# A change to a kernel

A Trainium2 kernel in raw Bass. Each change is traced through the code before it is run; then its result is given, and at the end why.

## The inputs

The reference program's inputs, by name, type and shape:

~~~text
x: float32 [6250, 128]
src: int32 [106250]
dst: int32 [106250]
edge_weight: float32 [106250]
L0_gnn_W1l: float32 [128, 128]
L0_gnn_b1l: float32 [128]
L0_gnn_W1r: float32 [128, 128]
L0_gnn_W2l: float32 [128, 128]
L0_gnn_b2l: float32 [128]
L0_gnn_W2r: float32 [128, 128]
L1_gnn_W_conv: float32 [128, 64]
L1_gnn_b_conv: float32 [64]
L1_gnn_W_lin: float32 [64, 128]
L1_gnn_b_lin: float32 [128]
L2_gnn_W1: float32 [128, 128]
L2_gnn_b1: float32 [128]
L2_gnn_W2: float32 [128, 128]
L2_gnn_b2: float32 [128]
L3_gnn_batch_ptr: int32 [11]
L3_gnn_W: float32 [3, 4, 128, 128]
L3_gnn_bias: float32 [3, 128]
L3_gnn_gamma: float32 [3, 128]
L3_gnn_beta: float32 [3, 128]
~~~

## The kernel

This version passes the check below. Parts that the changes do not touch are left out, as marked.

~~~python
import concourse.bass as bass
from concourse import mybir
from contextlib import ExitStack
import itertools
F32 = mybir.dt.float32
I32 = mybir.dt.int32
BF16 = mybir.dt.bfloat16
ALU = mybir.AluOpType
ACT = mybir.ActivationFunctionType
P = 128
N, D, E = 6250, 128, 106250
D1 = 64
TILES = -(-N // P)
LAST = N - (TILES - 1) * P
CHUNKS = 832
# ... lines 16 to 21 left out
RING = 64
SUB = 8
BATCH = 4
BODY = 16
GT = 7
# ... lines 27 to 29 left out
HOPS = 3
LAYERS = 3
LINKS = 16
STAGES = 5
assert RING >= AHEAD + 32 and RING >= NQ + TILES - 1 and STEPS % BODY == 0
assert CHUNKS % RING == 0 and TILES % GT == 0
CHP = 36
STP = CHP
# ... lines 38 to 51 stand in the diff
NEAR = 40
# ... lines 53 to 60 stand in the diff
        self.sparse, self.dense, self.lead, self.trail = sparse, dense, lead, trail
        self.ns = sum(sparse)
        assert self.ns + sum(dense) == TILES and not any(w % 2 for w in sparse)
        self.starts = [sum(dense[:k]) for k in range(len(dense) + 1)]
        self.pairs = self.ns // 2
        self.batches = self.pairs * STP // HB
        self.mm = sum(dense) * TILES
        self.beats = self.mm // 11
        order = [(-(-sum(dense[:k + 1]) * TILES * self.beats // self.mm) - 1, 0, self.ns + self.starts[k], w, k)
                 for k, w in enumerate(dense)]
        order += [(self.beat_of(sum(sparse[:q + 1]) // 2 * STP // HB - 1), 1, sum(sparse[:q]), w, q)
                  for q, w in enumerate(sparse)]
        self.order = sorted(order)
        self.ng = len(order)
        self.rank = {(o[1], o[4]): r for r, o in enumerate(self.order)}
        self.turns = [self.order[0][0] + 1]
        for o in self.order[1:-1]:
            self.turns.append(max(o[0] + 1, self.turns[-1] + gap))
        self.turns.append(max(self.order[-1][0] + 1, self.turns[-1] + last))
        self.zeros = 7 * (len(dense) - 1) + -(-TILES // (28 if dense[-1] == 1 else 7))
        self.zeros_short = 4 * len(dense)
    def place_of(self, m):
        k = sum(self.starts[i] * TILES <= m for i in range(1, len(self.dense)))
        return k, m - self.starts[k] * TILES
    def beat_of(self, batch):
# ... lines 86 to 93 stand in the diff
            q += 1
        return q
# ... lines 96 to 102 stand in the diff
NC = len(CUTS) - 1
AHEAD_OF_ROWS = 90
class Lanes:
    def __init__(self, chunk0, chunk1, lo, hi):
        self.edge0, self.lane, self.lo, self.hi = chunk0 * P, chunk1 - chunk0, lo, hi
        self.width = NEAR + self.lane + NEAR + 1
# ... lines 109 to 115 stand in the diff
GROUP0 = [sum(p.ng for p in SPLITS[:a]) for a in range(STG + 1)]
BATCH0 = [sum(p.batches for p in SPLITS[:a]) for a in range(STG + 1)]
PAIR0 = [sum(p.pairs for p in SPLITS[:a]) for a in range(STG + 1)]
BEAT0 = [sum(p.beats for p in SPLITS[:a]) for a in range(STG + 1)]
UNIT0 = [sum(len(SPLITS[i].dense) * FROM[i].ng for i in range(a)) for a in range(STG + 1)]
DENSE = [(a, k) for a in range(STG) for k in range(len(SPLITS[a].dense))]
SPARSE = [(a, q) for a in range(STG) for q in range(len(SPLITS[a].sparse))]
DENSE_AT = {g: i for i, g in enumerate(DENSE)}
SPARSE_AT = {g: i for i, g in enumerate(SPARSE)}
MOST = max(p.pairs for p in SPLITS)
NS = TILES - 1
RBLOCKS = -(-((TILES + 1) // 2) // RB)
WBLOCKS = -(-MOST // RB)
WINDOW = 40
PAIRS = (TILES + 1) // 2
EDGES = E + 66 * P
# ... lines 132 to 138 stand in the diff
    m = p.beat_of(c // HB) * p.mm // p.beats
    k, m = p.place_of(min(m, p.mm - 1))
    ends = itertools.accumulate(o[3] * p.dense[k] for o in FROM[a].order)
    return k * FROM[a].ng + sum(e <= m for e in ends) - AHEAD_UNITS
def turning(beat):
    return [(a, r) for a in range(STG) if 0 <= beat - BEAT0[a] < 2 * SPLITS[a].beats
            for r in range(SPLITS[a].ng) if BEAT0[a] + SPLITS[a].turns[r] == beat]
def unit_turn(a, k, u):
    return UNIT0[a] + k * FROM[a].ng + u
def ln_turn(a, r):
    return sum(SPLITS[i].ng for i in (1, 2, 4, 7, 10) if i < a) + (r * 2 if a == STG - 1 else r)
def xo_turn(a, r):
    return sum(SPLITS[i].ng for i in (0, 1, 2, 3, 4, 7, 10) if i < a) + r
def turns_back(kind):
    return kind not in (3, 4, "hop3")
def turn_no(a, r):
    return sum(SPLITS[i].ng for i in range(a) if turns_back(KINDS[i])) + r
ROWS = ["L0_gnn_b1l", "L0_gnn_b2l", "L1_gnn_b_lin", "L2_gnn_b1", "L2_gnn_b2"]
SQUARE = ["L0_gnn_W1l", "L0_gnn_W1r", "L0_gnn_W2l", "L0_gnn_W2r"]
def program(nc, A, out):
    ctx = ExitStack()
    with ctx:
# ... lines 161 to 164 left out
        def sem(name):
            return ctx.enter_context(nc.semaphore(name))
# ... lines 167 to 183 left out
        dinv = sb("dinv", [P, 2, TILES])
        dtmp = sb("dtmp", [P, 2, TILES])
        dmask = sb("dmask", [P, 2, TILES])
        ring_f = sb("ring_f", [P, CHP, D])
# ... lines 188 to 202 left out
        f_wgt = sb("f_wgt", [P, MOST * CHP])
        f_dst = sb("f_dst", [P, TILES, SPAN])
        f_win = sb("f_win", [P, MOST, CHP])
# ... lines 206 to 220 left out
        d2sq = sb("d2sq", [P, TILES])
# ... lines 222 to 227 left out
        high_parts = [x[:, :, :].rearrange("p t d -> p (t d)").bitcast(BF16).rearrange("p (t k d) -> p t k d", k=2, d=D)
                      for x in (hcur, acc)]
        ring = rflat[:, 0:RING * D].rearrange("p (r d) -> p r d", d=D)
        tb = rflat[:, RING * D:RING * D + GT * D].rearrange("p (t d) -> p t d", d=D)
# ... lines 232 to 238 stand in the diff
        zin = zz[:, 0:2 * GT, :]
        zT = zz[:, 2 * GT:4 * GT, :]
        zflat = zz[:, :, :].rearrange("p t d -> p (t d)")
        z4 = zz[:, 0:4, :]
        zT4 = [zz[:, 4:8, :], zz[:, 8:12, :]]
        hT4 = [zz[:, 12:16, :], zz[:, 16:20, :]]
# ... lines 245 to 250 left out
        wc = sb("wc", [P, D1])
        twice = sb("twice", [P, D1])
        wlin = sb("wlin", [D1, D])
        bc = sb("bc", [D1, 1])
# ... lines 255 to 263 left out
        iota = sb("iota", [P, P])
# ... lines 265 to 286 left out
        after = [3584 + 7 * sum(p.width for p in LISTS[:i]) for i in range(NC + 1)]
# ... lines 288 to 309 left out
        t_bank = [pwide[:, 1024 + i * 512:1536 + i * 512] for i in range(2)]
        o_bank = [pwide[:, 2048 + i * 512:2560 + i * 512] for i in range(2)]
        def names(text):
            return [sem(n) for n in text.split()]
# ... lines 314 to 316 left out
        landed = [sem(f"landed{q}") for q in range(NQ)]
# ... lines 318 to 322 left out
        v_group = sem("v_group")
# ... lines 324 to 326 left out
        zeroed_counts, zeroed_weights = ([sem(f"zeroed_{m}{i}") for i in range(ZQ)] for m in ("counts", "weights"))
        back = sem("back")
        norm_rdy, norm_ps, norm_turned, narrow_ps = names("norm_rdy norm_ps norm_turned narrow_ps")
        acc_final = sem("acc_final")
        v_same, e_out, lanes_free, w_nat = names("v_same e_out lanes_free w_nat")
# ... lines 332 to 342 stand in the diff
        ACC0 = BATCH
        STEP0 = RING
        table_v = table.rearrange("(t p) d -> p t d", p=P)
        out_v = out[0:(TILES - 1) * P, :].rearrange("(t p) d -> p t d", p=P)
        class Way:
            steps = STEPS
            chunks = CHUNKS
# ... lines 350 to 385 left out
        def x_of(a):
            return hcur if a % 2 == 0 else acc
# ... lines 388 to 395 left out
        def tiles_v(a):
            return tables[a % 2].rearrange("(t p) d -> p t d", p=P)
# ... lines 398 to 405 left out
        def uses_h(kind):
            return kind in (0, 1, "hop1")
        block = ctx.enter_context(nc.Block())
        @block.sync
        def _(sp):
# ... lines 411 to 417 left out
            def lane_load(to, a, p):
                whole_ = min((E - p.edge0) // p.lane, P)
                rest, n, at = E - p.edge0 - whole_ * p.lane, NEAR + 1, NEAR + p.lane
                rows_ = a[p.edge0:p.edge0 + whole_ * p.lane].rearrange("(p t) -> p t", t=p.lane)
                sp.dma_start(to[0:whole_, NEAR:at], rows_).then_inc(lanes_in, 16)
                ahead = min(whole_ + 1, P)
                rows_ahead = a[p.edge0 - p.lane:p.edge0 + (ahead - 1) * p.lane].rearrange("(p t) -> p t", t=p.lane)
                sp.dma_start(to[0:ahead, 0:NEAR], rows_ahead[:, p.lane - NEAR:p.lane]).then_inc(lanes_in, 16)
                if whole_ == P:
                    rows_ = a[p.edge0 + p.lane:p.edge0 + (P + 1) * p.lane].rearrange("(p t) -> p t", t=p.lane)
                    sp.dma_start(to[:, at:at + n], rows_[:, 0:n]).then_inc(lanes_in, 16)
                    return
                sp.dma_start(to[0:whole_ - 1, at:at + n], rows_[1:whole_, 0:n]).then_inc(lanes_in, 16)
                last = a[E - rest:E].rearrange("(p t) -> p t", p=1)
                sp.dma_start(to[whole_ - 1:whole_, at:at + min(rest, n)], last[:, 0:min(rest, n)]).then_inc(lanes_in, 16)
                sp.dma_start(to[whole_:whole_ + 1, NEAR:NEAR + rest], last).then_inc(lanes_in, 16)
# ... lines 434 to 443 left out
            for to, a, tail in ((e_dst, d, pad_i), (e_src, s, zflat.bitcast(I32)), (e_wgt, w, zflat)):
                sp.dma_start(to[0:E].rearrange("(p e) -> p e", p=50), a.rearrange("(p e) -> p e", p=50)).then_inc(e_out, 16)
                sp.dma_start(to[E:EDGES].rearrange("(p e) -> p e", p=P), tail[:, 0:66]).then_inc(e_out, 16)
            sp.dma_start(xres[:, 0:TILES - 1, :],
                         A["x"][0:(TILES - 1) * P, :].rearrange("(t p) d -> p t d", p=P)).then_inc(in_x, 16)
            sp.dma_start(xres[0:LAST, TILES - 1, :], A["x"][(TILES - 1) * P:N, :]).then_inc(in_x, 16)
            def load_h():
                sp.dma_start(hcur[:, 0:TILES - 1, :],
                             A["x"][0:(TILES - 1) * P, :].rearrange("(t p) d -> p t d", p=P)).then_inc(in_h, 16)
                sp.dma_start(hcur[0:LAST, TILES - 1, :], A["x"][(TILES - 1) * P:N, :]).then_inc(in_h, 16)
            def fast():
                wait_zeroed(sp, zeroed_counts, ZQ, EARLY.zeros_short)
# ... lines 456 to 462 left out
                for a in range(STG):
                    m = weights if a >= STAGES else counts
                    if a == STAGES:
                        sp.wait_ge(scattered[NC], LISTS[NC].lane * 16)
                    for k, w in enumerate(SPLITS[a].dense):
                        if a == 0 and k in CUTS:
                            sp.wait_ge(scattered[CUTS.index(k)], LISTS[CUTS.index(k)].lane * 16)
                        of = m[k * P:(k + 1) * P, :].rearrange("p (b n) -> p b n", n=512)
                        for u in range(FROM[a].ng):
                            n = unit_turn(a, k, u)
                            first, nb = FROM[a].order[u][2], FROM[a].order[u][3]
                            if a == STAGES and n < UNIT0[a] + SLOTS:
                                sp.wait_ge(unit_used, UNIT0[a])
                                sp.wait_ge(batch_done, BATCH0[a])
                            elif n >= SLOTS:
                                sp.wait_ge(unit_used, n - SLOTS + 1)
                            if a == STG - 1 and k == 0 and u == SLOTS:
                                sp.dma_start(x_of(a + 1)[:, :, :], x_kept).then_inc(f_back, 16)
                            to = (room_short if a < STAGES else room)[:, n % SLOTS, 0:nb * w * P].rearrange("p (b n) -> p b n", b=nb)
                            sp.dma_start(to, of[:, first:first + nb, 0:w * P]).then_inc(unit_in[n % SLOTS], 16)
                sp.wait_ge(f_out, (LATE.ng + (LATE.dense[-1] > 1)) * 16)
            def whole(way):
# ... lines 485 to 522 left out
                sp.dma_start(out[(TILES - 1) * P:N, :], acc[0:LAST, TILES - 1, :]).then_inc(out_done, 16)
# ... lines 524 to 526 left out
        def _(pool):
            pool.iota(iota_i[:, :], pattern=[[1, P]], base=0, channel_multiplier=0).then_inc(g_const, 1)
            pool.iota(ci[:, :], pattern=[[P, CG]], base=0, channel_multiplier=1).then_inc(g_const, 1)
            pool.iota(step_i, pattern=[[1, STEPS]], base=0, channel_multiplier=0).then_inc(g_const, 1)
# ... lines 531 to 535 left out
            for c in range(CHP):
                pool.memset(lows[:, :, c:c + 1], float(LOWS[c])).then_inc(g_lows, 1)
            def scatter(which, i):
                m = (weights if which == NC else counts).rearrange("s (n a) -> (s n) a", a=1)
                pool.indirect_dma_start(
                    out=m, out_offset=bass.IndirectOffsetOnAxis(ap=lane_idx[which][:, i:i + 1], axis=0),
                    in_=lane_val[which][:, i:i + 1], in_offset=None).then_inc(scattered[which], 16)
# ... lines 543 to 556 left out
            def fast():
                for i in range(AHEAD_OF_ROWS, LISTS[0].lane):
                    scatter(0, i)
                for which in range(1, NC):
                    pool.wait_ge(lanes_ready, which + 1)
                    wait_zeroed(pool, zeroed_counts, ZQ, 4 * CUTS[which + 1])
                    for i in range(LISTS[which].lane):
                        scatter(which, i)
                pool.wait_ge(lanes_ready, NC + 1)
                assert sum(QUOTA) == LISTS[NC].lane
                for a, p in enumerate(SPLITS):
                    rows_from = A["x"] if a == 0 else tables[a % 2]
                    if a:
                        pool.wait_ge(rows_out, GROUP0[a] * 16)
                    if a == 0:
# ... lines 572 to 581 stand in the diff
                                                in_offset=bass.IndirectOffsetOnAxis(ap=f_src[:, c:c + 1], axis=0)
                                                ).then_inc(chunk_in[slot], 16)
                        while a < STAGES and put * p.pairs * CHP < (c + 1) * (QUOTA[a] - WINDOW):
                            scatter(NC, sum(QUOTA[:a]) + put)
                            put += 1
                    while a < STAGES and put < QUOTA[a]:
                        scatter(NC, sum(QUOTA[:a]) + put)
# ... lines 589 to 623 left out
        def _(act):
# ... lines 625 to 628 left out
            act.dma_start(bc[:, :], A["L1_gnn_b_conv"].rearrange("(n a) -> n a", a=1)).then_inc(in_w, 16)
# ... lines 630 to 632 left out
            for i, n in enumerate(ROWS):
                act.dma_start(rows[:, i, :], A[n].partition_broadcast(P)).then_inc(in_w, 16)
            for i, n in enumerate(("bias", "gamma", "beta")):
# ... lines 636 to 638 left out
            zero_short(act, EARLY, counts, zeroed_counts, ZQ)
            def root_degrees():
                act.wait_ge(v_steps, 2)
                act.activation(dtmp[:, :, :], dtmp[:, :, :], ACT.Sqrt).then_inc(a_deg, 1)
            def fast():
# ... lines 644 to 652 stand in the diff
                bank = pstep[SPARSE_AT[a, k] % 2] if sparse_ else dense_bank[DENSE_AT[a, k] % 2]
                if sparse_:
                    act.wait_ge(batch_done, BATCH0[a] + sum(p.sparse[:k + 1]) // 2 * STP // HB)
                else:
                    act.wait_ge(unit_used, unit_turn(a, k + 1, 0))
                zT = zT4[G % 2][:, 0:w, :].rearrange("p t d -> p (t d)")
                if G >= 2:
                    act.wait_ge(lin_done, G - 1)
# ... lines 661 to 703 stand in the diff
                if a == STG - 1:
                    act.wait_ge(f_var, ln_turn(a, r) + 2)
                    act.activation(sd[:, 0:w], sd[:, 0:w], ACT.Sqrt).then_inc(f_sd, 1)
                    act.wait_ge(fin_rdy, r + 1)
                    if first + w == TILES:
                        act.dma_start(out[(TILES - 1) * P:N, :], x_to[0:LAST, TILES - 1, :]).then_inc(f_out, 16)
# ... lines 710 to 717 stand in the diff
                    act.activation(zT, t_bank[0][:, 0:w * P], ACT.Copy).then_inc(norm_turned, 1)
                act.wait_ge(xo_rdy, xo_turn(a, r) + 1)
                if kind in (0, 1, 2, 3):
                    act.dma_start(tiles_v(a + 1)[:, cols, :], t4[G % 2][:, 0:w, :]).then_inc(rows_out, 16)
                    return
                for j in range(w):
                    ins = act.activation(x_to[:, first + j, :], xres[:, first + j, :], ACT.Copy,
                                         scale=dinv[:, 1, first + j:first + j + 1])
                ins.then_inc(x_rdy, 1)
                if kind == 4:
                    act.dma_start(x_kept[:, cols, :], xres[:, cols, :]).then_inc(f_kept, 16)
                act.wait_ge(x_rdy, G + 1)
                act.dma_start(tiles_v(a + 1)[:, cols, :], x_to[:, cols, :]).then_inc(rows_out, 16)
# ... lines 731 to 735 left out
            def dense(way, a, kind, layer):
                if kind == 0:
                    act.wait_ge(v_tabs, 1)
                    wait_zeroed(act, zeroed_counts, ZQ, EARLY.zeros_short)
                def quarter(a, it, q):
                    act.wait_ge(pe_step, way.step(a) + it * RING + ((q + 1) * NQ - RING))
                    act.sem_inc(act_go, 1)
                    act.activation(stage[:, q * NQ:(q + 1) * NQ], src_idx[:, bass.ds(it * RING + q * NQ, NQ)],
                                   ACT.Copy).then_inc(idx_staged, 1)
# ... lines 745 to 756 left out
                scale = scale_of(kind)
                def scaled(g):
                    for j in range(GT):
                        ins = act.activation(zin[:, j, :], acc[:, bass.ds(g * GT + j, 1), :], ACT.Copy,
                                             scale=scale[:, bass.ds(g * GT + j, 1)])
# ... lines 762 to 765 left out
                def transposed(g):
                    act.wait_ge(zt_ps, a * GROUPS + g + 1)
                    act.sem_inc(act_go, 1)
                    for lo in range(0, n, 4):
                        hi = min(lo + 4, n)
                        last = act.activation(zT[:, lo:hi, :].rearrange("p t n -> p (t n)"),
                                              pT[:, lo * P:hi * P], ACT.Copy)
                    last.then_inc(zt_ready, 1)
                def hidden(g):
                    if kind == 2:
                        act.wait_ge(h64_ps, g + 1)
                        act.sem_inc(act_go, 1)
                        for lo, hi in ((0, 4), (4, 7)):
                            last = act.activation(zT[0:D1, GT + lo:GT + hi, :].rearrange("p t n -> p (t n)"),
                                                  pT[0:D1, lo * P:hi * P], ACT.Relu, bias=bc[:, :])
                        last.then_inc(h64_ready, 1)
                def norm(g):
                    first = {1: 0, 2: 1, 4: 2}.get(kind)
# ... lines 784 to 809 left out
        def _(pe):
# ... lines 811 to 820 left out
            for i in range(4):
                last = pe.transpose(pstep[0][:, i * P:(i + 1) * P], wraw[:, i, :], ident[:, :])
            last.then_inc(p_tabs, 1)
            slots = [pe.alloc_register(f"pe_slot{j}") for j in range(BODY)]
            def tables_and_degrees():
                pe.wait_ge(fast_rows, 2 * RBLOCKS * 16)
                pe.wait_ge(v_walk, 1)
                for k in range(RBLOCKS):
# ... lines 829 to 831 left out
                    last = pe.transpose(pwide[:, 1536 + at:1536 + at + n], rows_w[0:n, k, :], ident[0:n, 0:n])
                    if k * RB < MOST:
                        at = 1024 + (k + 1) * RB * CHP
                        last = pe.transpose(pwide[:, at:at + n], rows_sf[0:n, k, :], ident[0:n, 0:n])
# ... lines 836 to 842 left out
            def general():
# ... lines 844 to 848 left out
                for s in range(CG):
                    n = min(P, STEPS - s * P)
                    for k in range(CG):
                        last = pe.matmul(pT[0:n, 1024 + s:1025 + s], ge[:, k, s * P:s * P + n], ones[:, 0:1],
# ... lines 853 to 855 left out
                for k in range(CG):
                    last = pe.transpose(pO[:, k * P:(k + 1) * P], snat[:, k, :], ident[:, :])
                last.then_inc(p_tabs, 1)
                pe.wait_ge(v_walk, 2)
                for k in range(CG):
                    last = pe.transpose(pT[:, k * P:(k + 1) * P], dstep[:, k, :], ident[:, :])
                last.then_inc(p_tabs, 1)
                for k in range(CG):
                    last = pe.transpose(pT[:, 1024 + k * P:1024 + (k + 1) * P], wstep[:, k, :], ident[:, :])
# ... lines 865 to 878 left out
            def step(way, a, it, j, gathers):
                if j % BATCH == 0:
                    pe.wait_ge(hot_ready, way.built(a) + it * (BODY // BATCH) + (j // BATCH + 1))
                    pe.wait_ge(acc_done, way.added(a) + it * BODY + (j - (BATCH - 1)))
# ... lines 883 to 885 left out
                slot = pe.snap(slots[j], min_val=0, max_val=RING - 1)
                pe.matmul(pstep[j // BATCH % 2][:, j % BATCH * D:(j % BATCH + 1) * D], hot[:, j, :],
                          ring[:, bass.ds(slot, 1), :], start=True, stop=True).then_inc(pe_step, 1)
# ... lines 889 to 912 left out
            def batches(beat):
# ... lines 914 to 947 left out
            def sweep(a, p, m):
# ... lines 949 to 955 left out
                first, nb, n = FROM[a].order[u][2], FROM[a].order[u][3], unit_turn(a, k, u)
                bank = dense_bank[at % 2]
                begins, ends = done == 0, done == w * (TILES - 1)
                if begins and at >= 2:
                    b, kb = DENSE[at - 2]
                    pe.wait_ge(z_done, GROUP0[b] + SPLITS[b].rank[0, kb] + 1)
                if o == 0 and j == 0:
                    if k == 0 and a:
                        pe.wait_ge(x_rdy, GROUP0[a - 1] + u + 1)
                    pe.wait_ge(unit_in[n % SLOTS], (n // SLOTS + 1) * 16)
                own = KINDS[a] in (2, 3, 4)
# ... lines 967 to 979 left out
                if o == nb - 1:
                    ins.then_inc(unit_used, 1)
            def selves(a, bank, first, w, shared=False):
                for i in range(w):
                    parts = parts_of(a)
                    for k, part in enumerate(parts):
                        ins = pe.matmul(bank[:, i * P:(i + 1) * P], part[:, first + i, :], ident_short[:, :], start=False,
                                        stop=i == w - 1 and k == len(parts) - 1, skip_group_check=shared)
                return ins
            def edges(a, p, batch, n):
                pair, i = divmod(batch * HB + n, STP)
                q = p.group(pair)
                first, w, at = sum(p.sparse[:q]), p.sparse[q], SPARSE_AT[a, q]
                low = (2 * pair - first) * P + LOWS[i]
                bank = pstep[at % 2]
# ... lines 995 to 1007 stand in the diff
                    ins.then_inc(batch_done, 1)
            def turned(a, r):
                G, first, w = GROUP0[a] + r, SPLITS[a].order[r][2], SPLITS[a].order[r][3]
                pe.wait_ge(z_done, G + 1)
                if uses_h(KINDS[a]) and (r or KINDS[a] == 1):
                    pe.wait_ge(po_done, G)
                for j in range(w):
                    z = zT4[G % 2][:, j, :]
                    if KINDS[a] == 2:
                        ins = pe.matmul(t_bank[0][:, j * D1:(j + 1) * D1], z, twice[:, :], start=True, stop=True)
                    elif KINDS[a] not in (0, 1):
                        ins = pe.transpose(t_bank[0][:, j * P:(j + 1) * P], z, ident[:, :])
# ... lines 1020 to 1027 left out
                ins.then_inc(f_zt_ps, 1)
            def hidden(a, r):
                w = SPLITS[a].order[r][3]
                pe.wait_ge(f_zt_done, turn_no(a, r) + 1)
                for j in range(w):
                    ins = pe.transpose(t_bank[1][0:D1, j * P:(j + 1) * P], z4[:, j, 0:D1], ident[:, :])
                ins.then_inc(f_h_ps, 1)
            def mixed(a, r):
                G, w, kind = GROUP0[a] + r, SPLITS[a].order[r][3], KINDS[a]
                layer = (a - STAGES) // HOPS
                pe.wait_ge(z_done, G + 1)
                if uses_h(kind):
                    pe.wait_ge(f_zt_done, turn_no(a, r) + 1)
                if kind == 2:
                    pe.wait_ge(f_h_done, r + 1)
# ... lines 1043 to 1060 left out
            def dense(way, a, kind, layer):
# ... lines 1062 to 1064 left out
                with pe.Fori(0, GROUPS) as g:
                    pe.wait_ge(z_ready, a * GROUPS + g + 1)
                    pe.sem_inc(pe_go, 1)
                    for j in range(n):
                        last = pe.transpose(pT[:, j * P:(j + 1) * P], zin[:, j, :], ident[:, :])
                    last.then_inc(zt_ps, 1)
# ... lines 1071 to 1073 left out
                    if kind == 2:
                        zf = zT[:, 0:GT, :].rearrange("p t n -> p (t n)")
                        for lo, hi in ((0, 512), (512, GT * P)):
                            last = pe.matmul(pT[0:D1, lo:hi], wc[:, :], zf[:, lo:hi], start=True, stop=True)
                        last.then_inc(h64_ps, 1)
                        pe.wait_ge(h64_ready, g + 1)
                        pe.sem_inc(pe_go, 1)
                    for j in range(GT):
                        o = pO[:, j * P:(j + 1) * P]
                        z, h = zT[:, j, :], zT[:, GT + j, :]
                        if kind in (0, 1):
                            last = pe.matmul(o, z, w0[:, 2 * kind, :], start=True, stop=False)
                            last = pe.matmul(o, h, w0[:, 2 * kind + 1, :], start=False, stop=True)
                        elif kind == 2:
                            last = pe.matmul(o, zT[0:D1, GT + j, :], wlin[:, :], start=True, stop=True)
                        elif kind in (3, 4):
                            last = pe.matmul(o, z, w2[:, kind - 3, :], start=True, stop=True)
                        else:
# ... lines 1092 to 1094 left out
                            last = pe.matmul(o, z, w3[:, bass.ds(layer * (HOPS + 1) + k, 1), :],
                                             start=(k != 1), stop=True)
                    last.then_inc(o_ps, 1)
# ... lines 1098 to 1102 left out
        def _(dve):
            V = nc.vector
            count = [0]
            def link(ins):
                count[0] += 1
                ins.then_inc(v_chain, 1)
                dve.wait_ge(v_chain, count[0])
# ... lines 1110 to 1128 left out
            def summed(which):
                p, val = LISTS[which], lane_val[which][:, :]
                dst, eq, src, key, mask, lost = lanes[which][0:6]
                mid = slice(NEAR, NEAR + p.lane)
# ... lines 1133 to 1135 left out
                if which < NC:
# ... lines 1137 to 1141 left out
                    V.reduce_sum(same[:, which:which + 1], eq[:, mid], axis=mybir.AxisListType.X).then_inc(v_same, 1)
                    dve.wait_ge(v_same, which + 1)
# ... lines 1144 to 1158 left out
            def place(which):
                p, val = LISTS[which], lane_val[which][:, :]
                l_dst, l_dst2, l_src, l_f0, l_f1, l_i5, l_i6 = (v[:, NEAR:NEAR + p.lane] for v in lanes[which][0:7])
                l_si, l_hi, l_di, l_lo = (v.bitcast(I32) for v in (l_dst, l_src, l_i5, l_i6))
                link(V.tensor_scalar(l_f0, l_dst, float(p.hi), None, ALU.is_lt))
                link(V.tensor_scalar(l_f1, l_dst, float(p.lo), None, ALU.is_ge))
                link(V.tensor_tensor(l_f0, l_f0, l_f1, ALU.mult))
                link(V.tensor_scalar(l_i5, l_i5, 0.5, None, ALU.is_lt))
                link(V.tensor_tensor(l_f0, l_f0, l_i5, ALU.mult))
                link(V.tensor_tensor(val, val, l_f0, ALU.mult))
                link(V.tensor_single_scalar(l_lo, step_i[:, 0:p.lane], 255, ALU.bitwise_and))
                link(V.tensor_copy(l_f1, l_lo))
# ... lines 1171 to 1178 stand in the diff
                link(V.tensor_tensor(l_dst, l_dst, l_f1, ALU.add))
                link(V.tensor_scalar(l_src, l_src, spare[:, 0:1], None, ALU.subtract))
                link(V.tensor_tensor(l_src, l_src, l_f0, ALU.mult))
                link(V.tensor_scalar(l_src, l_src, spare[:, 0:1], None, ALU.add))
                link(V.tensor_copy(l_di, l_dst))
# ... lines 1184 to 1189 left out
                link(V.tensor_copy(l_dst2, l_hi))
# ... lines 1191 to 1234 left out
            lo, mid, hi = begun[0:1, 0:2 * full:2], begun[0:1, 1:2 * full:2], begun[0:1, 2:2 * full + 1:2]
# ... lines 1236 to 1311 left out
            def tables():
                dve.wait_ge(fast_rows, 2 * RBLOCKS * 16)
                last = MIX + 3
# ... lines 1315 to 1353 left out
            def general():
# ... lines 1355 to 1370 left out
                for k in range(CG):
                    last = V.tensor_scalar(ge[:, k, :], step_f, cf[:, k:k + 1], None, ALU.is_ge)
                last.then_inc(p_walk, 1)
# ... lines 1374 to 1391 left out
                for k in range(CG):
                    last = V.tensor_scalar(dstep[:, k, :], dstep[:, k, :], base_col[:, k:k + 1], None, ALU.subtract)
                last.then_inc(v_walk, 1)
# ... lines 1395 to 1417 left out
            def walk(stepped, added, lo, hi, weighted, to_all, width):
                with dve.Fori(lo, hi) as it:
                    for q in range(0, BODY, 4):
                        dve.load(tiles[q % 8:q % 8 + 4], tile_row[0:1, bass.ds(it * BODY + q, 4)])
                        for j in range(q, q + BATCH):
# ... lines 1423 to 1426 left out
                            if j == q:
                                dve.wait_ge(pe_step, stepped + it * BODY + (j + BATCH))
                            dve.wait_ge(acc_done, added + it * BODY + (j + 1))
                            dve.sem_inc(dve_go, 1)
                            to = to_all[:, bass.ds(tile, 1), :]
# ... lines 1432 to 1434 left out
                dve.wait_ge(acc_done, added + (hi * BODY + 1))
# ... lines 1436 to 1454 left out
            def then(ins):
                fast_count[0] += 1
                ins.then_inc(f_chain, 1)
                dve.wait_ge(f_chain, fast_count[0])
# ... lines 1459 to 1464 left out
            def fast():
                tables()
                dve.wait_ge(in_x, 32)
                for at in range(0, TILES, 7):
                    ins = split_up(lambda k: part_of(0, k)[:, at:at + 7, :], xres[:, at:at + 7, :], first_rest)
                    then(ins)
# ... lines 1471 to 1473 left out
                link(V.tensor_tensor(d2sq[:, :], dinv[:, 1, :], dinv[:, 1, :], ALU.mult))
                dve.sem_inc(fast_go, 1)
                V.memset(lanes[NC][1].bitcast(I32), PAD_DST)
                V.memset(lanes[NC][4].bitcast(I32), 0)
                V.memset(lanes[NC][6], 0.0).then_inc(lanes_free, 1)
                dve.wait_ge(lanes_in, 16 * (LOADS + MORE_LOADS))
                summed(NC)
# ... lines 1481 to 1507 stand in the diff
                layer = (a - STAGES) // HOPS
                sl = slice(first, first + w)
                xo, tt = xres[:, sl, :], t4[G % 2][:, 0:w, :]
                po = o_bank[G % 2][:, 0:w * P].rearrange("p (t d) -> p t d", d=D)
                if G >= 2:
                    dve.wait_ge(x_rdy, min(G - 1, GROUP0[STG - 1]))
                if kind in (1, 2, 4, "hop2"):
                    row = rows3[:, 0, layer:layer + 1, :] if kind == "hop2" else rows[:, kind:kind + 1, :]
                    then(V.tensor_tensor(xo, xo, row.broadcast_to([P, w, D]), ALU.add))
                if 1 <= G <= GROUP0[STAGES - 1] + 1:
                    dve.wait_ge(rows_out, min(G, GROUP0[STAGES - 1]) * 16)
# ... lines 1519 to 1539 left out
                if kind == "hop1" and layer == 0:
                    dve.wait_ge(f_kept, SPLITS[STAGES - 1].ng * 16)
# ... lines 1542 to 1558 left out
                turn = ln_turn(a, r)
# ... lines 1560 to 1606 left out
            def passed_on_short(a, r, tt, ins):
                first, w = SPLITS[a].order[r][2], SPLITS[a].order[r][3]
                ins.then_inc(xo_rdy, 1)
                dve.wait_ge(xo_rdy, xo_turn(a, r) + 1)
                if a == 1:
                    split_up(lambda k: narrow_part(k)[:, first:first + w, :], tt[:, :, 0:D1]).then_inc(x_rdy, 1)
                else:
                    split_up(lambda k: part_of(a + 1, k)[:, first:first + w, :], tt).then_inc(x_rdy, 1)
                dve.wait_ge(x_rdy, GROUP0[a] + r + 1)
# ... lines 1616 to 1630 left out
            def dense(way, a, kind, layer):
# ... lines 1632 to 1639 left out
                if kind in (1, 2, 4, "hop2"):
                    row = rows3[:, 0, bass.ds(layer, 1), :] if kind == "hop2" else rows[:, kind:kind + 1, :]
# ... lines 1642 to 1656 left out
                def finished(g):
                    G = a * GROUPS + g
# ... lines 1659 to 1683 left out
                        chained(V.tensor_tensor(t[:, :, :], po, (outacc if kind == "hop3" else xres)[:, sl, :], ALU.add))
# ... lines 1685 to 1749 left out
            def final():
                total = STAGES + LAYERS * HOPS
                for g in range(GROUPS):
                    G = g + total * GROUPS
# ... lines 1754 to 1782 left out
~~~

## The check

Each version is built for the chip and then run in the instruction-level simulator with its race detector on. The run must end, and the outputs must be finite and agree with the reference within bounds. A version can fail by a data race, a semaphore race, a deadlock, NaN or inf, wrong values, a read of memory that it has not written, or a refusal by the build. The simulator fills memory that was never written with NaN and refuses most reads of bytes that still belong to an earlier tile. The race detector takes semaphore waits and drains, with what follows from them, as order. Queue order serves between TensorE's matmuls and transposes, except in the row-tile case below; on another engine it does not order a compute instruction's write after an earlier compute instruction's read, whatever the distance. It also counts as data races, when nothing orders them, two engines on one PSUM bank and 32-partition quadrant, reads included; two matmuls from different row tiles of one tiling mode into one bank and quadrant; and two Pool instructions in which different Q7 cores both read or both write the same 16 partitions, the cores being counted from each operand's start partition. A wait on an engine's compute instruction covers its earlier compute instructions. Most reads of SBUF or PSUM bytes last written under another tensor's name are refused, padding included.

## Change 1, to the kernel above

~~~diff
--- before.py
+++ after.py
@@ -38,14 +38,15 @@
 MIX = 16
 BIAS = 16
 RB = 3
-HOTS = 27
+RS = 24
+PB = 4
 HB = 3
 WIN = 64
 LOWS = [min(max((15 * c - 56) >> 1, 0), 2 * P - WIN) for c in range(CHP)]
 LEAD, TRAIL = 6, 8
 GAP = 4
 FAR = 8
-QUOTA = [32, 154, 72, 142, 132]
+QUOTA = [34, 164, 77, 152, 140]
 SLOTS = 6
 UNIT = 4
 ZQ = 2
@@ -53,8 +54,8 @@
 WIDE = 680
 WALK = 15
 STG = 14
-FH = 5
-assert STP % HB == 0 and HOTS % HB == 0 and 2 * MIX + 4 == CHP
+FH = 3
+assert STP % HB == 0 and RS % HB == 0 and 2 * MIX + 4 == CHP
 KINDS = [0, 1, 2, 3, 4] + ["hop1", "hop2", "hop3"] * LAYERS
 class Split:
     def __init__(self, sparse, dense, lead=LEAD, trail=TRAIL, gap=GAP, last=GAP):
@@ -86,8 +87,14 @@
         return self.lead + batch * (self.beats - self.lead - self.trail) // self.batches
     def batches_by(self, beat):
         return sum(self.beat_of(i) <= beat for i in range(self.batches))
+    def after(self, beat, ahead):
+        return min(self.batches_by(beat) + ahead, self.batches) - 1
+    def summed_by(self, r):
+        return self.after(self.order[r][0] + 1, 2)
+    def turned_by(self, r, more=0):
+        return self.after(self.turns[r] + more, 2)
     def moved_on(self, r):
-        return min(self.batches_by(self.turns[r] + 1), self.batches) + FH
+        return self.after(self.turns[r] + 1, FH)
     def group(self, pair):
         q = 0
         while sum(self.sparse[:q + 1]) <= 2 * pair:
@@ -96,7 +103,7 @@
 PARTS = 3
 FIRST = Split([4, 4], [4] * 9 + [3, 2], 108, -6)
 EARLY = Split([4, 4], [4] * 9 + [3, 2], 12, 8)
-LATE = Split([4, 4, 4, 4, 2], [4] * 7 + [3], 9, -2, last=2)
+LATE = Split([4, 4, 4, 4], [4] * 7 + [3, 2], 9, -2, last=2)
 SECOND = Split([4, 4], [4] * 9 + [3, 2], 12, 8, FAR, FAR)
 SPLITS = [FIRST, SECOND] + [EARLY] * 3 + [LATE] * 9
 CUTS = [0, 3, 7, len(EARLY.dense)]
@@ -109,7 +116,7 @@
         assert NEAR < self.lane <= self.edge0
 LISTS = [Lanes(chunk0, chunk1, (EARLY.ns + 4 * CUTS[i]) * P, min((EARLY.ns + 4 * CUTS[i + 1]) * P, N))
          for i, (chunk0, chunk1) in enumerate(((132, 347), (334, 619), (607, CHUNKS)))]
-LISTS.append(Lanes(300, CHUNKS, LATE.ns * P, N))
+LISTS.append(Lanes(265, CHUNKS, LATE.ns * P, N))
 LOADS = 6 * (NC - 1) + 10 + 2 * NC
 MORE_LOADS = 15
 FROM = [SPLITS[max(a - 1, 0)] for a in range(STG)]
@@ -132,7 +139,8 @@
 BOUNDS = [(max(0, 17 * P * n - 1500) // (P * P), min((17 * P * n + 1500) // (P * P), CG - 1)) for n in range(1, TILES)]
 SPAN = CHP - WALK
 WB = SPAN // HB
-assert SPAN % HB == 0 and HOTS * WIN <= (SPAN - 7) * P and SPAN >= MIX + 3 and SPAN >= BODY
+assert SPAN % HB == 0 and PB * HB * (WIN + P) <= 2 * (SPAN - 7) * P and SPAN >= MIX + 3 and SPAN >= BODY
+assert RS + PB * HB <= CHP
 AHEAD_UNITS = 6
 def pace(a, c):
     p = SPLITS[a]
@@ -232,7 +240,11 @@
         t = rflat[:, (RING + GT) * D:(RING + 2 * GT) * D].rearrange("p (t d) -> p t d", d=D)
         stage = sb("stage", [P, RING], I32)
         hot = sb("hot", [P, SPAN, P])
-        windows = hot[:, :, :].rearrange("p s (h d) -> p (s h) d", d=WIN)
+        shorts = hot[:, :, :].rearrange("p s d -> p (s d)").bitcast(BF16)
+        windows = shorts[:, 0:PB * HB * WIN].rearrange("p (s d) -> p s d", d=WIN)
+        row_low = shorts[:, PB * HB * WIN:PB * HB * (WIN + P)].rearrange("p (s d) -> p s d", d=P)
+        row_high, row_mid = (ring_f[:, RS + i * PB * HB // 2:RS + (i + 1) * PB * HB // 2, :].rearrange(
+            "p s d -> p (s d)").bitcast(BF16).rearrange("p (s d) -> p s d", d=P) for i in range(2))
         rest_of = hot[:, SPAN - 7:SPAN, :]
         first_rest = rflat[:, small + TILES * D // 2:small + TILES * D // 2 + 7 * D].rearrange("p (t d) -> p t d", d=D)
         zz = sb("zz", [P, 4 * GT, D])
@@ -332,11 +344,11 @@
         scattered = [sem(f"scattered{i}") for i in range(NC + 1)]
         v_begun, off_ready, fast_rows, p_fast, v_x, in_h, fast_go, parts_rdy = names(
             "v_begun off_ready fast_rows p_fast v_x in_h fast_go parts_rdy")
-        chunk_in = [sem(f"chunk_in{c}") for c in range(CHP)]
+        chunk_in = [sem(f"chunk_in{c}") for c in range(RS)]
         unit_in = [sem(f"unit_in{i}") for i in range(SLOTS)]
-        (unit_used, hot_built, batch_done, x_rdy, rows_out, z_done, f_zt_ps, f_zt_done, f_h_ps, f_h_done,
+        (unit_used, row_high_in, row_parts_in, batch_done, x_rdy, rows_out, z_done, f_zt_ps, f_zt_done, f_h_ps, f_h_done,
          lin_done, po_done, f_var, f_sd, xo_rdy, fin_rdy, f_chain, f_kept, f_back, f_out) = names(
-            "unit_used hot_built batch_done x_rdy rows_out z_done f_zt_ps f_zt_done f_h_ps f_h_done "
+            "unit_used row_high_in row_parts_in batch_done x_rdy rows_out z_done f_zt_ps f_zt_done f_h_ps f_h_done "
             "lin_done po_done f_var f_sd xo_rdy fin_rdy f_chain f_kept f_back f_out")
         pool_go, pe_go, act_go, dve_go, sp_go = names("pool_go pe_go act_go dve_go sp_go")
         DEG = STEPS
@@ -572,10 +584,9 @@
                         wait_zeroed(pool, zeroed_weights, 1, LATE.zeros)
                     put = 0
                     for c in range(p.pairs * CHP):
-                        pair, slot = divmod(c, CHP)
-                        if PAIR0[a] + pair > 0:
-                            freed = (PAIR0[a] + pair - 1) * STP + slot
-                            pool.wait_ge(batch_done, freed // HB + 1)
+                        turn, slot = divmod(PAIR0[a] * CHP + c, RS)
+                        if turn:
+                            pool.wait_ge(row_parts_in, ((turn - 1) * RS + slot) // HB + 1)
                         if a and c % 2 == 0 and pace(a, c) > 0:
                             pool.wait_ge(unit_used, UNIT0[a] + pace(a, c))
                         pool.indirect_dma_start(out=ring_f[:, slot, :], out_offset=None, in_=rows_from[:, :],
@@ -644,9 +655,34 @@
                 root_degrees()
                 act.wait_ge(fast_go, 1)
                 wait_zeroed(act, zeroed_weights, 1, LATE.zeros)
-                for a in range(STG):
-                    for r in range(SPLITS[a].ng):
-                        post(a, r)
+                for a, p in enumerate(SPLITS):
+                    for batch in range(p.batches):
+                        high_rows(a, batch)
+                        for r in range(p.ng):
+                            if p.summed_by(r) == batch:
+                                sums_out(a, r)
+                        for r in range(p.ng):
+                            if turns_back(KINDS[a]) and p.turned_by(r) == batch:
+                                turned_out(a, r)
+                        for r in range(p.ng):
+                            if KINDS[a] == 2 and p.turned_by(r, 1) == batch:
+                                hidden_out(a, r)
+                        for r in range(p.ng):
+                            if p.moved_on(r) == batch:
+                                moved_out(a, r)
+            def high_rows(a, batch):
+                n = BATCH0[a] + batch
+                (turn, slot), at = divmod(n * HB, RS), n % PB * HB
+                if n >= PB:
+                    act.wait_ge(batch_done, n - PB + 1)
+                for i in range(HB):
+                    act.wait_ge(chunk_in[slot + i], (turn + 1) * 16)
+                    if a >= STAGES:
+                        ins = act.activation(row_high[:, at + i, :], ring_f[:, slot + i, :], ACT.Copy,
+                                             scale=f_wgt[:, batch * HB + i:batch * HB + i + 1])
+                if a < STAGES:
+                    ins = act.activation(row_high[:, at:at + HB, :], ring_f[:, slot:slot + HB, :], ACT.Copy)
+                ins.then_inc(row_high_in, 1)
             def sums_out(a, r):
                 G, p = GROUP0[a] + r, SPLITS[a]
                 _, sparse_, first, w, k = p.order[r]
@@ -661,43 +697,43 @@
                 if a <= 2 and G - GROUP0[1] >= 2:
                     act.wait_ge(narrow_ps, min(G - GROUP0[1] - 1, SECOND.ng))
                 act.activation(zT, bank[:, 0:w * P], ACT.Copy).then_inc(z_done, 1)
-            def soon(a, r):
-                p = SPLITS[a]
-                return KINDS[a] in (4, "hop3") and 0 < r < p.ng and p.order[r][0] <= p.turns[r - 1] + 1
-            def post(a, r):
+            def turned_out(a, r):
                 kind, G, p = KINDS[a], GROUP0[a] + r, SPLITS[a]
-                _, sparse_, first, w, k = p.order[r]
+                first, w = p.order[r][2], p.order[r][3]
+                cols = slice(first, first + w)
+                x_to = x_of(a + 1)
+                hT = hT4[G % 2][:, 0:w, :].rearrange("p t d -> p (t d)")
+                act.wait_ge(f_zt_ps, turn_no(a, r) + 1)
+                if kind == 2:
+                    for j in range(w):
+                        ins = act.activation(z4[:, j, 0:D1], t_bank[0][:, j * D1:(j + 1) * D1], ACT.Copy,
+                                             scale=dinv[:, 0, first + j:first + j + 1])
+                    ins.then_inc(f_zt_done, 1)
+                if kind in ("hop1", "hop2"):
+                    for j in range(w):
+                        ins = act.activation(x_to[:, first + j, :], t_bank[0][:, j * P:(j + 1) * P], ACT.Copy,
+                                             scale=d2sq[:, first + j:first + j + 1])
+                    ins.then_inc(x_rdy, 1)
+                if uses_h(kind):
+                    act.activation(hT, t_bank[1][:, 0:w * P], ACT.Copy).then_inc(f_zt_done, 1)
+                elif kind != 2:
+                    act.sem_inc(f_zt_done, 1)
+                if kind in ("hop1", "hop2"):
+                    act.wait_ge(x_rdy, G + 1)
+                    act.dma_start(tiles_v(a + 1)[:, cols, :], x_to[:, cols, :]).then_inc(rows_out, 16)
+            def hidden_out(a, r):
+                w = SPLITS[a].order[r][3]
+                act.wait_ge(f_h_ps, r + 1)
+                act.activation(hT4[(GROUP0[a] + r) % 2][0:D1, 0:w, :].rearrange("p t d -> p (t d)"),
+                               t_bank[1][0:D1, 0:w * P], ACT.Relu, bias=bc[:, :]).then_inc(f_h_done, 1)
+            def moved_out(a, r):
+                kind, G, p = KINDS[a], GROUP0[a] + r, SPLITS[a]
+                first, w = p.order[r][2], p.order[r][3]
                 cols = slice(first, first + w)
                 x_to = x_of(a + 1)
                 zT = zT4[G % 2][:, 0:w, :].rearrange("p t d -> p (t d)")
-                hT = hT4[G % 2][:, 0:w, :].rearrange("p t d -> p (t d)")
-                if not soon(a, r):
-                    sums_out(a, r)
-                if turns_back(kind):
-                    act.wait_ge(f_zt_ps, turn_no(a, r) + 1)
-                    if kind == 2:
-                        for j in range(w):
-                            ins = act.activation(z4[:, j, 0:D1], t_bank[0][:, j * D1:(j + 1) * D1], ACT.Copy,
-                                                 scale=dinv[:, 0, first + j:first + j + 1])
-                        ins.then_inc(f_zt_done, 1)
-                    if kind in ("hop1", "hop2"):
-                        for j in range(w):
-                            ins = act.activation(x_to[:, first + j, :], t_bank[0][:, j * P:(j + 1) * P], ACT.Copy,
-                                                 scale=d2sq[:, first + j:first + j + 1])
-                        ins.then_inc(x_rdy, 1)
-                    if uses_h(kind):
-                        act.activation(hT, t_bank[1][:, 0:w * P], ACT.Copy).then_inc(f_zt_done, 1)
-                    elif kind != 2:
-                        act.sem_inc(f_zt_done, 1)
-                    if kind in ("hop1", "hop2"):
-                        act.wait_ge(x_rdy, G + 1)
-                        act.dma_start(tiles_v(a + 1)[:, cols, :], x_to[:, cols, :]).then_inc(rows_out, 16)
-                if kind == 2:
-                    act.wait_ge(f_h_ps, r + 1)
-                    act.activation(hT4[G % 2][0:D1, 0:w, :].rearrange("p t d -> p (t d)"), t_bank[1][0:D1, 0:w * P],
-                                   ACT.Relu, bias=bc[:, :]).then_inc(f_h_done, 1)
-                if soon(a, r + 1):
-                    sums_out(a, r + 1)
+                if kind in ("hop1", "hop2"):
+                    return
                 if kind in (1, 2, 4, "hop3"):
                     act.wait_ge(f_var, ln_turn(a, r) + 1)
                     act.activation(sd[:, 0:w], sd[:, 0:w], ACT.Sqrt).then_inc(f_sd, 1)
@@ -710,8 +746,6 @@
                         cols = slice(first, TILES - 1)
                     if cols.stop > first:
                         act.dma_start(out_v[:, cols, :], x_to[:, cols, :]).then_inc(f_out, 16)
-                    return
-                if kind in ("hop1", "hop2"):
                     return
                 if kind == 1:
                     act.wait_ge(norm_ps, r + 1)
@@ -995,13 +1029,14 @@
                 begins, ends = 2 * pair == first and i == 0, 2 * pair + 2 == first + w and i == STP - 1
                 own = KINDS[a] in (2, 3, 4)
                 if n == 0:
-                    pe.wait_ge(hot_built, BATCH0[a] + batch + 1)
+                    pe.wait_ge(row_parts_in, BATCH0[a] + batch + 1)
                 if begins and at >= 2:
                     b, qb = SPARSE[at - 2]
                     pe.wait_ge(z_done, GROUP0[b] + SPLITS[b].rank[1, qb] + 1)
-                pe.wait_ge(chunk_in[i], (PAIR0[a] + pair + 1) * 16)
-                one, row = windows[:, ((BATCH0[a] + batch) * HB + n) % HOTS, :], ring_f[:, i, :]
-                ins = pe.matmul(bank[:, low:low + WIN], row, one, start=begins, stop=ends and not own, skip_group_check=True)
+                at_ = ((BATCH0[a] + batch) * HB + n) % (PB * HB)
+                for k, rows_ in enumerate((row_high, row_mid, row_low)):
+                    ins = pe.matmul(bank[:, low:low + WIN], rows_[:, at_, :], windows[:, at_, :], start=begins and k == 0,
+                                    stop=ends and not own and k == 2, skip_group_check=True)
                 if ends and own:
                     ins = selves(a, bank, first, w, True)
                 if n == HB - 1:
@@ -1171,8 +1206,9 @@
                 apart = float(CUTS[which] * 512) if which < NC else 0.0
                 link(V.tensor_scalar(l_f1, l_f1, spare[:, 1:2], apart, ALU.add, ALU.add))
                 link(V.tensor_scalar(l_dst, l_dst, float(-(LATE if which == NC else EARLY).ns * P), None, ALU.add))
-                if which == NC - 1:
-                    link(V.tensor_scalar(l_dst2, l_dst, float(EARLY.starts[-2] * P), float(P), ALU.is_ge, ALU.mult))
+                if which >= NC - 1:
+                    wider = float((LATE if which == NC else EARLY).starts[-2] * P)
+                    link(V.tensor_scalar(l_dst2, l_dst, wider, float(P), ALU.is_ge, ALU.mult))
                     link(V.tensor_tensor(l_dst, l_dst, l_dst2, ALU.add))
                 link(V.tensor_tensor(l_dst, l_dst, l_f1, ALU.subtract))
                 link(V.tensor_tensor(l_dst, l_dst, l_f0, ALU.mult))
@@ -1481,27 +1517,31 @@
                 place(NC)
                 for a, p in enumerate(SPLITS):
                     for batch in range(p.batches):
-                        n = BATCH0[a] + batch
-                        if n >= HOTS // HB:
-                            dve.wait_ge(batch_done, n - HOTS // HB + 1)
-                        for i in range(HB):
-                            ins = one_hot(a, batch * HB + i)
-                        ins.then_inc(hot_built, 1)
-                        due(n)
-                for n in range(BATCH0[STG], BATCH0[STG] + FH + 1):
-                    due(n)
-            def due(n):
-                for a, p in enumerate(SPLITS):
-                    for r in range(p.ng):
-                        if BATCH0[a] + p.moved_on(r) == n:
-                            post(a, r)
-            def one_hot(a, s):
-                pair, c = divmod(s, CHP)
-                to, at = windows[:, (BATCH0[a] * HB + s) % HOTS, :], f_win[:, pair, c:c + 1]
+                        row_parts(a, batch)
+                        for r in range(p.ng):
+                            if p.moved_on(r) == batch:
+                                post(a, r)
+            def row_parts(a, batch):
+                n, (pair, c) = BATCH0[a] + batch, divmod(batch * HB, CHP)
+                slot, at = n * HB % RS, n % PB * HB
+                rows_, high = ring_f[:, slot:slot + HB, :], row_high[:, at:at + HB, :]
+                mid, low = row_mid[:, at:at + HB, :], row_low[:, at:at + HB, :]
+                if n >= PB:
+                    dve.wait_ge(batch_done, n - PB + 1)
+                places = f_win[:, pair, c:c + HB].rearrange("p (s a) -> p s a", a=1).broadcast_to([P, HB, WIN])
+                nodes = iota[:, 0:WIN].rearrange("p (a d) -> p a d", a=1).broadcast_to([P, HB, WIN])
+                V.tensor_tensor(windows[:, at:at + HB, :], nodes, places, ALU.is_equal)
+                dve.wait_ge(row_high_in, n + 1)
                 if a < STAGES:
-                    return V.tensor_scalar(to, iota[:, 0:WIN], at, None, ALU.is_equal)
-                return V.tensor_scalar(to, iota[:, 0:WIN], at, f_wgt[:, pair * CHP + c:pair * CHP + c + 1],
-                                       ALU.is_equal, ALU.mult)
+                    ins = V.tensor_tensor(rows_, rows_, high, ALU.subtract)
+                else:
+                    for i in range(HB):
+                        ins = V.scalar_tensor_tensor(rows_[:, i, :], rows_[:, i, :],
+                                                     f_wgt[:, batch * HB + i:batch * HB + i + 1], high[:, i, :],
+                                                     ALU.mult, ALU.subtract)
+                then(ins)
+                then(V.tensor_copy(mid, rows_))
+                V.tensor_tensor(low, rows_, mid, ALU.subtract).then_inc(row_parts_in, 1)
             def post(a, r):
                 kind, G = KINDS[a], GROUP0[a] + r
                 first, w = SPLITS[a].order[r][2], SPLITS[a].order[r][3]
~~~

### Trace

**Step 1. Inventory, in diff order.**
- Constants: `HOTS` goes; `RS = 24` and `PB = 4` arrive; `QUOTA` and `FH` (5 to 3) change.
- Split: `after`, `summed_by`, `turned_by` and a new `moved_on` map beats to batch numbers, clipped to the last batch.
- `LATE` becomes 4 sparse groups and `[4]*7+[3,2]`. `LISTS[NC]` starts at chunk 265.
- Asserts: the bf16 areas must fit `hot` and `ring_f`.
- Buffers: `windows` and `row_low` are bf16 in `hot`; `row_high` and `row_mid` are bf16 in `ring_f` slots 24..35.
- Semaphores: `chunk_in` has 24; `hot_built` goes; `row_high_in` and `row_parts_in` arrive.
- Pool: gather slots recycle on `row_parts_in`.
- ACT: a batch loop with `high_rows`, `sums_out`, `turned_out`, `hidden_out`, `moved_out`.
- PE: three bf16 matmuls per chunk.
- DVE: `place` widens for `NC`; `row_parts` replaces `one_hot`; `post` runs at `moved_on`.

**Step 2. Counts.** `QUOTA` sums to 34+164+77+152+140 = 567, and 832-265 = 567. `LATE` has 16 sparse tiles and 28+5 = 33 dense, 49 in all. The lane width is 40+567+41 = 648, below `WIDE` 680; whether `WIDE` bounds the buffer stands in left-out lines. For lane loading, (106250-33920)//567 = 127 whole lanes with rest 321, so the same five-DMA branch is taken. `f_out` expects 13+1, and the last group of width 2 issues both DMAs.

**Step 3. The widened placement.** `LATE.starts` is 0,4,...,28,31,33, so `starts[-2]` is 31. Tile 31 plus one P lands at 32, which is 8*4, the start of row block 8. `l_dst2` is overwritten later by `V.tensor_copy(l_dst2, l_hi)`, so its scratch use there is harmless.

**Step 4. Sizes of the bf16 areas.** `hot` holds 21*128*2 = 5376 bf16 elements. `windows` takes 768 and `row_low` 1536, ending at 2304, below `rest_of` at 14*128*2 = 3584. `row_high` covers slots 24..29 and `row_mid` 30..35, each 6*256 = 1536 = 12*128. All stay under the names `hot` and `ring_f`.

**Step 5. Could a gather overwrite a row still in use?** Chunk 24 has turn 1, slot 0, and waits `row_parts_in` at 1. That increment sits on the last DVE read of batch 0, and DVE had waited `row_high_in`, which follows ACT's reads. Chunk 47 waits for 23//3+1 = 8, batch 7. The order holds. `row_high`, `row_mid`, `row_low` and `windows` reuse position n % 4 after `batch_done` reaches n-3, so batch n-4 has been multiplied. DVE's subtraction and copy chain goes through `then`, so the read-after-write cases have waits.

**Step 6. Values.** high + mid + low splits the fp32 row into three bf16 parts and the 0/1 windows are exact. Only `begins and k == 0` sets `start`, so the bank's bits are cleared once per group, as the Trainium skill's PSUM page requires of an accumulation group. Both operands are bf16. No fault here.

**Step 7. Does the new ACT order agree with PE's order?** Formerly each group ran `sums_out`, then its turn. Now all `sums_out` of a batch come before any `turned_out`. The question is whether clipping puts groups in one batch that depend on each other.

FIRST: lead 108, trail -6, 182 beats, 48 batches. The last dense group ends at beat 181; `batches_by(182)` is 45, so it is summed at batch 46. Its turn is beat 182, also batch 46, and the last sparse group (beat 186) is summed at 47. Each turn precedes the next sum. FIRST gets through.

**Step 8. Stage 1, SECOND.** Lead 12, trail 8: `beat_of(b)` = 12 + b*162//48, and `beat_of(47)` = 12+158 = 170. So `batches_by` is 48 from beat 170 on.

Orders near the end: dense 8 at 159, sparse 1 at 170, dense 9 at ceil(39*49*182/2009)-1 = 173, dense 10 at 181. As ranks these are 9, 10, 11, 12. With gap 8 the turns are 160, 171, 179, 187.

`summed_by` is `after(beat + 1, 2)` = min(48+2, 48)-1 = 47 for ranks 10, 11 and 12 alike. `turned_by(10)` is `after(171, 2)` = 47 too.

**Step 9. Batch 47 of stage 1 on ACT.** The loop body runs `high_rows(1, 47)`, then `sums_out(1,10)`, `sums_out(1,11)`, `sums_out(1,12)`, and only then `turned_out(1,10)`.

`sums_out(1,12)` is dense 10 and has `act.wait_ge(unit_used, unit_turn(a, k + 1, 0))`, every unit of stage 1, which PE reaches at beat 181.

PE before that: `turned(1,11)` falls at beat 179. SECOND is kind 1, so `uses_h` holds and it executes `pe.wait_ge(po_done, G)` with G = `GROUP0[1]`+11, hence the group of rank 10 must be finished by the reader of its output. That output comes from `mixed(1,10)`, which has `if uses_h(kind): pe.wait_ge(f_zt_done, turn_no(a, r) + 1)` ahead of its matmuls. For kind 1 the increment is `act.activation(hT, ...).then_inc(f_zt_done, 1)` in `turned_out(1,10)`.

So `turned_out(1,10)` stands behind `sums_out(1,12)` on ACT's queue; `sums_out(1,12)` needs PE at beat 181; PE cannot pass rank 10's mixing, or beat 179, without `turned_out(1,10)`.

**Step 10. Could another increment break the cycle?** `f_zt_done` rises only in `turned_out` on the printed lines, once per group in either arm, and ACT issues in order. The earlier `act.wait_ge(lin_done, G - 1)` in `sums_out` appears to point the same way, since the zT buffer of rank 12 is that of rank 10; the line that increments `lin_done` is left out. The removed `post` ran `turned_out`'s work for rank 10 before the sums of ranks 11 and 12, so this dependence is new. The beat loop is left out, but the Split's beats and `turning` fix turn 179 before the end of dense 10 at 181.

**Step 11. Remaining places.** LATE's last two groups (beats 146 and 147) are also both summed at batch 95; with turns at 147 and 149 that may be closer, but stage 1 comes first. Use of `MOST` 8 against blocks of 3 pairs in the table building stands mostly in left-out lines.

**Step 12. Weighing.** The data-path buffers, recycling and arithmetic hold on the printed lines. The clipping at batch 47 of stage 1 makes ACT wait for PE while PE waits for a later ACT instruction, independent of timing. The forecast is that the run stops in a deadlock during the second stage.

Verdict before the run: it deadlocks (chance of passing: 4 in 100).

### Result

The version deadlocked.

~~~text
DeadlockException: Deadlock detected!
simulate(): machine quiescent with 53 timeline(s) still parked — deadlock:
  core 0 I-25076: parked on SemWait { wait: SyncWait { sync_type: semaphore, id: 214, ant_name: Some("unit_used"), wait_mode: sem_ge_imm, wait_value: Some(26), wait_reg: None }, receive_overhead_ns: 8 }
  core 0 I-280: parked on SemWait { wait: SyncWait { sync_type: semaphore, id: 214, ant_name: Some("unit_used"), wait_mode: sem_ge_imm, wait_value: Some(15), wait_reg: None }, receive_overhead_ns: 0 }
  core 0 I-37353: parked on SemWait { wait: SyncWait { sync_type: semaphore, id: 222, ant_name: Some("f_zt_done"), wait_mode: sem_ge_imm, wait_value: Some(1), wait_reg: None }, receive_overhead_ns: 29 }
[cut]
~~~

## Trying a fix

The printed part of the message shows waits for `unit_used` 26 and 15 and for `f_zt_done` 1; the rest is cut. 26 is `unit_turn(0, 2, 0)`, the wait of `sums_out(0, 1)`; `f_zt_done` 1 is the wait of `mixed(0, 0)`. `FIRST` has lead 108, so `batches_by` is 0 for all early beats, and `after(beat, 2)` gives batch 1 to six sums. ACT issues them before `turned_out(0, 0)`, which PE needs. `moved_on` adds a second knot: with `FH` 3 the first posts stand behind `row_parts(0, 2)`, whose `high_rows` follow those sums. The same ordering closes the cycle at batch 47 of stage 1. A repair must issue one batch's work by beat and, before the first batch's beat, keep posts with their sums. Sorting cures both ends of every stage.

~~~diff
--- before.py
+++ after.py
@@ -89,5 +89,6 @@
         return sum(self.beat_of(i) <= beat for i in range(self.batches))
     def after(self, beat, ahead):
-        return min(self.batches_by(beat) + ahead, self.batches) - 1
+        by = self.batches_by(beat)
+        return min(by + (ahead if by else 2), self.batches) - 1
     def summed_by(self, r):
         return self.after(self.order[r][0] + 1, 2)
@@ -659,16 +660,16 @@
                     for batch in range(p.batches):
                         high_rows(a, batch)
+                        work = []
                         for r in range(p.ng):
                             if p.summed_by(r) == batch:
-                                sums_out(a, r)
-                        for r in range(p.ng):
+                                work.append((p.order[r][0], 3, r, sums_out))
                             if turns_back(KINDS[a]) and p.turned_by(r) == batch:
-                                turned_out(a, r)
-                        for r in range(p.ng):
+                                work.append((p.turns[r], 0, r, turned_out))
                             if KINDS[a] == 2 and p.turned_by(r, 1) == batch:
-                                hidden_out(a, r)
-                        for r in range(p.ng):
+                                work.append((p.turns[r] + 1, 1, r, hidden_out))
                             if p.moved_on(r) == batch:
-                                moved_out(a, r)
+                                work.append((p.turns[r] + 1, 2, r, moved_out))
+                        for _, _, r, part in sorted(work):
+                            part(a, r)
             def high_rows(a, batch):
                 n = BATCH0[a] + batch
~~~

In the lead of `FIRST`, ACT now runs sum 17, turn 18 and move 19 before sum 35, and DVE posts after `row_parts(0, 1)`. At batch 47 of stage 1, turn 171 and move 172 precede sums 173 and 181. Buffers and counts are untouched. The left-out PE beat loop is the main risk: a norm soon after its turn could need a post that waits for a gather paced by later units. The table building with `MOST` 8 and a data race also remain possible. Chance of passing: 66 in 100.

The patched version passed the check.

The run confirms that the check passes, though the patched version was not run on a chip. The patch cures the cycle and keeps the batch loop; it gives up preparing batch 2 before the posts of groups 0 to 4. "Sorting cures both ends of every stage" is false for stage 0's start, where by recount the changed `after` is needed too. No run tested either hunk alone. The forecast's norm risk rested on left-out PE lines.

## Why change 1 failed

The deciding rule comes from the code: ACT and DVE each issue their work in program order, so work that PE needs at an earlier beat must not stand behind a wait for a later beat. Two pieces of work with one batch number have no such order unless the loop gives it.

In stage 0 the sums of groups 0 to 5 and `turned_out(0,0)` all fall in batch 1. Before the change, `post` ran each group's turn, where it had one, before the next sum; the `soon` kinds have no turn. DVE's posts stood behind `one_hot`, which waited for no ACT work.

A chip would hang too: the Trainium skill's page on debugging hangs lists unsatisfiable semaphore waits as a cause.

The trace in hindsight. The mechanism was right but placed a stage late; step 9 supplied the `sums_out` before `turned_out` cycle that decides the case. Step 7 is false in "FIRST gets through" and, for the groups in the lead, in "Each turn precedes the next sum": only the last groups were counted, and the lead was passed over. Step 12 is false in "during the second stage"; it is the first, and "The clipping at batch 47 of stage 1" is not what was met. The cycle of steps 8 and 9 recounts correctly (47, 47, turns 171 and 179) but was not reached; in the patched version `turned_out(1,10)` is sorted at 171, ahead of `sums_out(1,12)` at 181. Step 10's `lin_done` point rested on left-out lines. Step 11's doubt about `LATE` stays unsettled for the failing version.

To carry over. When one engine's loop is re-keyed from groups to batches, list which groups fall into the same batch, above all at the start, where the lead keeps the batch count at zero, and at the clipped end. Then check, within a batch and from one batch to the next, that no engine issues a wait ahead of work that must be done before the wait can be met. Here that means a sum ahead of an earlier group's turn on ACT, and a later batch's `row_parts` ahead of a due post on DVE.
